# Moving the per-node edge-weight sums from one partition row to node columns through DRAM and one TensorE transpose

A Trainium2 kernel in raw Bass, reviewed for correctness before it was run.

## The reference

~~~python
import numpy as np
import jax
import jax.numpy as jnp
def _softmax(x, axis=-1):
    return jax.nn.softmax(x, axis=axis)
def _gelu(x):
    return jax.nn.gelu(x, approximate=True)
def _silu(x):
    return jax.nn.silu(x)
def _sigmoid(x):
    return jax.nn.sigmoid(x)
def _layernorm(x, axis=-1, eps=1e-05):
    m = jnp.mean(x, axis=axis, keepdims=True)
    v = jnp.var(x, axis=axis, keepdims=True)
    return (x - m) / jnp.sqrt(v + eps)
def _scatter_add(tgt, idx, src, axis=0):
    return tgt.at[idx].add(src)
def _segment_sum(src, seg, n):
    return jax.ops.segment_sum(src, seg, n)
kernel_name = 'mk_gnn_resnorm_d2_gnn_r8_118ed0'
def setup_inputs(seed: int=0):
    np.random.seed(seed)
    _w = jnp.asarray
    def _rec_inputs():
        import jax
        import jax.numpy as jnp
        _gk = jax.random.key(seed)
        x = -0.0002117 + 1 * jax.random.normal(jax.random.fold_in(_gk, 1), (6250, 256), jnp.float32)
        _s = jax.random.randint(jax.random.fold_in(_gk, 2), (50000,), 0, 6250, jnp.int32)
        _d = jax.random.randint(jax.random.fold_in(_gk, 3), (50000,), 0, 6250, jnp.int32)
        _loop = jnp.arange(6250, dtype=jnp.int32)
        src = jnp.concatenate([_s, _d, _loop])
        dst = jnp.concatenate([_d, _s, _loop])
        _o = jnp.argsort(dst, stable=True)
        src = src[_o]
        dst = dst[_o]
        edge_weight = jax.random.uniform(jax.random.fold_in(_gk, 13), (106250,), jnp.float32, 0.0, 0.999998)
        edge_weight_n2 = jax.random.uniform(jax.random.fold_in(_gk, 14), (106250,), jnp.float32, 0.0, 0.999998)
        return (x, src, dst, edge_weight, edge_weight_n2)
    x, src, dst, edge_weight, edge_weight_n2 = _rec_inputs()
    def _L0_gnn_setup():
        import jax, jax.numpy as jnp
        import numpy as np
        N_NODES = 12500
        N_EDGES = 100000
        DIM = 256
        EPS = 1e-05
        key = jax.random.key(seed)
        ks = jax.random.split(key, 12)
        H = DIM
        s = 1.0 / np.sqrt(H)
        s2 = 1.0 / np.sqrt(2 * H)
        return {'feat': jax.random.normal(ks[0], (N_NODES, DIM), dtype=jnp.float32), 'src': jax.random.randint(ks[1], (N_EDGES,), 0, N_NODES, dtype=jnp.int32), 'dst': jax.random.randint(ks[2], (N_EDGES,), 0, N_NODES, dtype=jnp.int32), 'iw': jax.random.uniform(ks[3], (N_EDGES,), dtype=jnp.float32), 'ow': jax.random.uniform(ks[4], (N_EDGES,), dtype=jnp.float32), 'gamma': jnp.ones((DIM,), jnp.float32), 'beta': jnp.zeros((DIM,), jnp.float32), 'W_in': jax.random.uniform(ks[5], (H, H), jnp.float32, -s, s), 'b_in': jax.random.uniform(ks[6], (H,), jnp.float32, -s, s), 'W_out': jax.random.uniform(ks[7], (H, H), jnp.float32, -s, s), 'b_out': jax.random.uniform(ks[8], (H,), jnp.float32, -s, s), 'W_x2i': jax.random.uniform(ks[9], (2 * H, 2 * H), jnp.float32, -s2, s2), 'b_x2i': jax.random.uniform(ks[10], (2 * H,), jnp.float32, -s2, s2), 'W_h2h': jax.random.uniform(ks[11], (H, 2 * H), jnp.float32, -s, s)}
    _L0_gnn_all = _L0_gnn_setup()
    _L0_gnn_in = {k: v for k, v in _L0_gnn_all.items() if k in ('gamma', 'beta', 'W_in', 'b_in', 'W_out', 'b_out', 'W_x2i', 'b_x2i', 'W_h2h')}
    del _L0_gnn_all
    def _L1_gnn_setup():
        import jax, jax.numpy as jnp
        import numpy as np
        N = 12500
        E = 400000
        F_IN = 256
        F_OUT = 256
        def _spmm(edge_index, edge_weight, x, n):
            dst, src = (edge_index[0], edge_index[1])
            msg = edge_weight[:, None] * x[src]
            return jax.ops.segment_sum(msg, dst, num_segments=n)
        key = jax.random.key(seed)
        k1, k2, k3, k4, k5 = jax.random.split(key, 5)
        feature = jax.random.normal(k1, (N, F_IN), dtype=jnp.float32)
        edge_index = jax.random.randint(k2, (2, E), 0, N)
        edge_weight = jax.random.uniform(k3, (E,), dtype=jnp.float32)
        stdv = 1.0 / np.sqrt(F_OUT)
        weight = jax.random.uniform(k4, (F_IN, F_OUT), dtype=jnp.float32, minval=-stdv, maxval=stdv)
        bias = jax.random.uniform(k5, (F_OUT,), dtype=jnp.float32, minval=-stdv, maxval=stdv)
        return {'feature': feature, 'edge_weight': edge_weight, 'weight': weight, 'bias': bias, 'edge_index': edge_index, 'mode': 2}
    _L1_gnn_all = _L1_gnn_setup()
    _L1_gnn_in = {k: v for k, v in _L1_gnn_all.items() if k in ('weight', 'bias')}
    del _L1_gnn_all
    return {'x': x, 'src': src, 'dst': dst, 'edge_weight': edge_weight, 'edge_weight_n2': edge_weight_n2, 'L0_gnn_gamma': _L0_gnn_in['gamma'], 'L0_gnn_beta': _L0_gnn_in['beta'], 'L0_gnn_W_in': _L0_gnn_in['W_in'], 'L0_gnn_b_in': _L0_gnn_in['b_in'], 'L0_gnn_W_out': _L0_gnn_in['W_out'], 'L0_gnn_b_out': _L0_gnn_in['b_out'], 'L0_gnn_W_x2i': _L0_gnn_in['W_x2i'], 'L0_gnn_b_x2i': _L0_gnn_in['b_x2i'], 'L0_gnn_W_h2h': _L0_gnn_in['W_h2h'], 'L1_gnn_weight': _L1_gnn_in['weight'], 'L1_gnn_bias': _L1_gnn_in['bias']}
def reference(x, src, dst, edge_weight, edge_weight_n2, L0_gnn_gamma, L0_gnn_beta, L0_gnn_W_in, L0_gnn_b_in, L0_gnn_W_out, L0_gnn_b_out, L0_gnn_W_x2i, L0_gnn_b_x2i, L0_gnn_W_h2h, L1_gnn_weight, L1_gnn_bias):
    import jax
    import jax.numpy as jnp
    def _L0_gnn_ref(feat, src, dst, iw, ow, gamma, beta, W_in, b_in, W_out, b_out, W_x2i, b_x2i, W_h2h):
        import jax, jax.numpy as jnp
        import numpy as np
        N_NODES = 12500
        N_EDGES = 100000
        DIM = 256
        EPS = 1e-05
        N = feat.shape[0]
        num_steps = 1
        mean = jnp.mean(feat, axis=0)
        var = jnp.var(feat, axis=0)
        h = (feat - mean) * jax.lax.rsqrt(var + EPS) * gamma + beta
        for _ in range(num_steps):
            feat_in = h @ W_in + b_in
            feat_out = h @ W_out + b_out
            a_in = jax.ops.segment_sum(feat_in[src] * iw[:, None], dst, num_segments=N)
            a_out = jax.ops.segment_sum(feat_out[dst] * ow[:, None], src, num_segments=N)
            a = jnp.concatenate((a_in, a_out), axis=1)
            xi = a @ W_x2i + b_x2i
            hh = h @ W_h2h
            i_i, i_n = jnp.split(xi, 2, axis=1)
            h_i, h_n = jnp.split(hh, 2, axis=1)
            input_gate = jax.nn.sigmoid(i_i + h_i)
            new_gate = jnp.tanh(i_n + h_n)
            h = new_gate + input_gate * (h - new_gate)
        return h
    def _L1_gnn_ref(feature, edge_weight, weight, bias, edge_index, mode):
        import jax, jax.numpy as jnp
        import numpy as np
        N = 12500
        E = 400000
        F_IN = 256
        F_OUT = 256
        def _spmm(edge_index, edge_weight, x, n):
            dst, src = (edge_index[0], edge_index[1])
            msg = edge_weight[:, None] * x[src]
            return jax.ops.segment_sum(msg, dst, num_segments=n)
        if mode in (1, 2):
            feature = feature - jnp.mean(feature, axis=0, keepdims=True)
        if mode == 2:
            std = jnp.std(feature, axis=0, ddof=1) + 0.0001
            feature = feature / std
        support = _spmm(edge_index, edge_weight, feature, feature.shape[0])
        output = support @ weight
        return output + bias
    edge_index = jnp.stack([src, dst])
    x = _layernorm(x + _L0_gnn_ref(x, src, dst, edge_weight, edge_weight_n2, L0_gnn_gamma, L0_gnn_beta, L0_gnn_W_in, L0_gnn_b_in, L0_gnn_W_out, L0_gnn_b_out, L0_gnn_W_x2i, L0_gnn_b_x2i, L0_gnn_W_h2h), axis=-1)
    x = _layernorm(x + _L1_gnn_ref(x, edge_weight, L1_gnn_weight, L1_gnn_bias, edge_index, 2), axis=-1)
    return x
_drawn_inputs = setup_inputs
def setup_inputs(seed=0):
    import zlib
    import numpy as np
    out = dict(_drawn_inputs(seed))
    spreads = {'L0_gnn_gamma': (1.0, 0.2), 'L0_gnn_beta': (0.0, 0.1)}
    factors = {'L0_gnn_b_x2i': 8.0}
    for name, (base, spread) in spreads.items():
        noise = np.random.default_rng([zlib.crc32(name.encode()), seed]).standard_normal(out[name].shape)
        drawn = base * np.exp(spread * noise) if base else spread * noise
        out[name] = jnp.asarray(drawn.astype(out[name].dtype))
    for name, factor in factors.items():
        out[name] = (out[name] * factor).astype(out[name].dtype)
    return out
~~~

## The kernel before

This version passed the check below.

Parts that the change does not touch are left out, as marked.

~~~python
import concourse.bass as bass
import concourse.mybir as mybir
from contextlib import ExitStack
P = 128
N, D, E = 6250, 256, 106250
NT = -(-N // P)
NTP = NT + 1
FULL = N // P
TAIL = N - FULL * P
CPG = 4
GE = CPG * P
NG = -(-(E // GE + NT) // 8) * 8
NG_PLAIN = -(-(-(-E // GE)) // 8) * 8
NC = NG * CPG
NM = NG_PLAIN * CPG
NX = NC - NM
UR = 256
NU = E // UR + NT
RW = 4
SUMS = 258
MW = 260
MROWS = NG * GE
SPAN = 6
SPANS = FULL // SPAN
FIRST = 20
GATES = 3
RING = 4
LAST_ROWS = 8
LAST_HOTS = 6
LAST_SUMS = 4
PARTS = E // GE + NT
GATHERED = NG_PLAIN
FREED = GATHERED - LAST_ROWS
UNIT_BITS = 9
FIRST_END = E // GE
EPS = 1e-5
# ... lines 37 to 39 left out
ALU = mybir.AluOpType
ACT = mybir.ActivationFunctionType
AX = mybir.AxisListType
# ... lines 43 to 56 left out
    for t in range(turn * peeled):
        step(t, t % turn)
    with engine.Fori(peeled, FULL // turn) as i:
        for s in range(turn):
            step(turn * i + s, s)
    for t in range(FULL, FULL + 1 + after):
        step(t, t % turn)
def gnn_program(nc, x, src, dst, edge_weight, edge_weight_n2, gamma, beta, w_in, b_in, w_out, b_out,
                w_x2i, b_x2i, w_h2h, w_l1, b_l1, out):
    ctx = ExitStack()
    with ctx:
        def sb(name, shape, dt=F32):
            return ctx.enter_context(nc.sbuf_tensor(name, shape, dt))
        def dram(name, shape, dt=F32):
            return nc.dram_tensor(name, shape, dt, kind="Internal").ap()
        class Semaphores(dict):
            def __missing__(self, name):
                self[name] = ctx.enter_context(nc.semaphore(name))
                return self[name]
        S = Semaphores()
        const_rows = dram("const_rows", [2, 2 * D])
        x1_table = dram("x1_table", [NT * P, D])
        group_row = dram("group_row", [NG], I32)
        records = dram("records", [NG * GE, 4])
        messages = dram("messages", [MROWS, MW])
        gate_rows = dram("gate_rows", [NT * P, 3 * D])
        node_a = sb("node_a", [P, NTP, D])
        node_c = sb("node_c", [P, NTP, MW])
        X_AT = RING * CPG * MW + 2 * NC
        COLUMNS_W = 4 * D + 7 * NC
        arena = sb("arena", [P, COLUMNS_W + X_AT + 4160])
        columns, work = arena[:, 0:COLUMNS_W], arena[:, COLUMNS_W:COLUMNS_W + X_AT + 4160]
        def area(at, shape, dt=F32):
            n = 1
            for d in shape:
                n *= d
            v = work[:, at:at + n]
            if len(shape) == 2:
                v = v.rearrange("p (a b) -> p a b", b=shape[1])
            elif len(shape) == 3:
                v = v.rearrange("p (a b c) -> p a b c", b=shape[1], c=shape[2])
            return v if dt == F32 else v.bitcast(dt)
        flat_c = node_c[:, :, :].rearrange("p t d -> p (t d)")
        def part_c(k, n=1):
            return flat_c[:, k * NC:(k + n) * NC]
        win, mask, scan, rank, half_win, half_unit, upper_half, win_b = (part_c(k) for k in range(8))
        mask_i, scan_i = mask.bitcast(I32), scan.bitcast(I32)
        win_m, scan_m, rank_m, half_win_m, upper_m = (v[:, 0:NM] for v in (win, scan, rank, half_win, upper_half))
        mask_im, scan_im = mask_i[:, 0:NM], scan_i[:, 0:NM]
        kept, rest_cnt = sb("kept", [P, NX]), sb("rest_cnt", [P, NTP // 2])
        rest_code = kept[:, :]
        rec = part_c(8, 4).rearrange("p (c k) -> p c k", k=4)
        reload = part_c(8, 4).rearrange("p (h q k) -> p h q k", h=2, k=4)
# ... lines 110 to 117 left out
        BACK_W = 2 * CPG * PARTS
# ... lines 119 to 130 left out
        dev = sb("dev", [P, 2])
        ident, ones, upper = sb("ident", [P, P]), sb("ones", [P, P]), sb("upper", [P, P])
        iota = sb("iota", [P, P])
        iota_w = sb("iota_w", [P, NTP])
# ... lines 135 to 170 left out
        tab = area(hot_at + 2048, [RING, D])
        extra = hot_at + 3584
        cx, cg, ct = (area(extra + a, [n]) for a, n in ((0, D), (D, 3 * D), (4 * D, D)))
        pair = area(hot_at + 2048, [RING, 4, MW])
        gates_in = columns[:, 8 * D:8 * D + GATES * 4 * D].rearrange("p (k n) -> p k n", k=GATES)
        ub, gb = area(2048, [2, 2 * D]), area(3072, [2, 2 * D])
        st = area(hot_at, [2, 4, P])
        node_rows = area(hot_at + 2048, [2, D])
        result = wx[:, :, :].rearrange("p k (u d) -> p (k u) d", d=D)
        xn, hn = area(hot_at + 1024, [2, D]), area(hot_at + 1536, [2, D])
        shifted = area(hot_at + 1024, [2, 2 * D])
        mean_t = area(hot_at + 2048, [2, P])
        turned = area(hot_at + 1024, [4, 2, P])
        last_hot = [hot[:, k, :, :] for k in range(2)] + [area(hot_at + 2304 + k * GE, [CPG, P]) for k in range(LAST_HOTS - 2)]
        last_rows = arena[:, BACK_W:BACK_W + LAST_ROWS * CPG * D].rearrange("p (k c) -> p k c", k=LAST_ROWS)
        assert LAST_ROWS & LAST_ROWS - 1 == 0 and BACK_W <= 4 * D + NC and BACK_W + LAST_ROWS * CPG * D <= COLUMNS_W + 2048
        assert PARTS % (4 * RING) == 0 and PARTS <= NG
        slot_row = low_tab[0:1, 0:PARTS]
        parts_i, parts_n = (area(hot_at + 4928 + k * PARTS, [PARTS])[0:1, :] for k in range(2))
        xs, xt = area(X_AT, [RING, 2 * D]), area(X_AT + 3904, [D])
        shift_t, bio_t, w_t = area(X_AT + 2048, [2, P]), area(X_AT + 2304, [4, P]), area(X_AT + 2880, [8, P])
        const_row = xs[0:1, 2:4, :]
        in_sums = node_a[:, :, :].rearrange("p t d -> p (t d)").rearrange("p (k n) -> p k n", k=2)
        low_tiles = NTP // 2
        in_w_row = flat_c[0:1, low_tiles * MW:low_tiles * MW + NTP * P]
        in_w = sb("in_w", [P, NT])
        neg_mean = in_w
        const_b = area(0, [2, 2 * D])
        def hot_flat(h):
            return hot[:, h, :, :].rearrange("p a b -> p (a b)")
        def halves(v):
            return v.rearrange("p (k n) -> p k n", k=2)
        def bank(name, n=1):
            return ctx.enter_context(nc.psum_tensor(name, [P, n * 2 * D], F32))
        banks23, banks67 = bank("ps23", 2), bank("ps67", 2)
        ps = [bank("ps0"), bank("ps1")] + [banks23[:, k * 2 * D:(k + 1) * 2 * D] for k in range(2)] + [bank("ps4"), bank("ps5")]
        ps += [banks67[:, k * 2 * D:(k + 1) * 2 * D] for k in range(2)]
        unit, picked = banks23[:, 0:NM], banks67[:, 0:NM]
        numbers_in, numbers_out = banks67[:, NM:NM + P], ps[6][:, D + P:2 * D]
        def tile_of(table, t, d=D):
            return table[:, bass.ds(t, 1), 0:d].rearrange("p o d -> p (o d)")
        def row_view(v):
            return v.rearrange("(o n) -> o n", o=1)
        edges = ((src, raw_si, "ends_loaded"), (dst, raw_di, "ends_loaded"),
                 (edge_weight, raw[2], "weight_loaded"), (edge_weight_n2, raw[3], "weight_loaded"))
        PLAIN, ALL = NG_PLAIN // RING, NG // RING
        PAIRS = NU // 2
        def pairs_of(g):
            done = [(n * PAIRS + RING * (PLAIN - FIRST) - 1) // (RING * (PLAIN - FIRST)) for n in (g - RING * FIRST, g + 1 - RING * FIRST)]
            return list(range(max(done[0], 0), min(done[1], PAIRS)))
        PACKED = NTP // 2
        LOW_BITS, WIN_BITS = 13, 6
        RANKED = 14
        CLEARED = 2 * NTP // 5
        BASES_T = 5
        LAST = PARTS
        LAST_TURNS = LAST // RING
        LOADS_W = 9 * 16
        STATS = FULL // 2 + 1
        SUMMED = FULL // (2 * RING)
        SQUARED = SUMMED + 1 + FULL // 4
        SHIFTS = SQUARED + 5
        XPAIRS = FULL // 2
        X_SHIFT = 1 + XPAIRS // RING
        PREP = RANKED
        BATCHES = -(-NT // RING)
        TURN_LAG, WEIGH_LAG, FINAL_LAG = 2, 3, 4
        def final_sum(t):
            return ps[6 + t % 2][:, 0:D]
        def whole_by(t):
            return FIRST_END + t
        def finals_of(g, lag):
            return [t for t in range(NT) if min(whole_by(t) + lag, LAST) == g]
        def batch(b):
            return range(b * RING, min((b + 1) * RING, NT))
        message_units = messages.rearrange("(n p j) c -> n p (j c)", p=P, j=UR // P)
        def units_of(engine, q):
            v = engine.value_load(pair_row[0:1, bass.ds(q, 1)]).with_bounds(min_val=0, max_val=(NU - NT) * (1 + (1 << UNIT_BITS)))
            return [(v & ((1 << UNIT_BITS) - 1)).with_bounds(min_val=0, max_val=NU - NT),
                    (v >> UNIT_BITS).with_bounds(min_val=0, max_val=NU - NT)]
        def scales_of(g):
            return [b for b in range(BATCHES) if batch(b)[-1] in finals_of(g - 1, FINAL_LAG)]
        block = ctx.enter_context(nc.Block())
        @block.sync
        def _(sp):
# ... lines 256 to 275 left out
            sp.dma_start(group_row.rearrange("(h g) -> g h", h=2), dlowi[:, :],
                         allow_slow_non_contiguous=True).then_inc(S["low_tabs"], 16)
            sp.wait_ge(S["low_tabs"], 16)
            sp.dma_start(low_tab[:, :], row_view(group_row)).then_inc(S["low_tabs"], 16)
            sp.wait_ge(S["low_tabs"], 32)
            def x_load(q, s):
# ... lines 282 to 298 left out
            def out_turn(i, first=False):
                for s in range(RING):
                    out_loads(RING * i + s, s)
                    if first and s == 1:
                        sp.wait_ge(S["prep_mm"], 4)
                        sp.dma_start(cx, x[0:P, :]).then_inc(S["cx_loaded"], 16)
                        sp.wait_ge(S["slots_ready"], 1)
                        sp.dma_start(in_w_row.rearrange("p (k d) -> p k d", d=D),
                                     zeros[0:1, :, 0:D].broadcast_to([1, NTP * P // D, D])).then_inc(S["row_cleared"], 16)
                    if s == (3 if first else 2) and is_tile(i):
                        sp.wait_ge(S["c_h"], i + 1)
                        sp.wait_ge(S["c_turned"], i + 1)
                        if isinstance(i, int) and i + 1 == FULL:
                            sp.dma_start(cx[0:TAIL, :], x[FULL * P:N, :]).then_inc(S["cx_loaded"], 16)
                        elif is_tile(i + 1):
                            sp.dma_start(cx, x[bass.ds((i + 1) * P, P), :]).then_inc(S["cx_loaded"], 16)
                    if s == 3 and is_tile(i):
                        sp.wait_ge(S["c_sum"], i + 1)
                        sp.dma_start(gate_rows[bass.ds(i * P, P), :], cg).then_inc(S["c_stored"], 16)
            out_turn(0, first=True)
            for i in range(1, FULL - 1):
                out_turn(i)
            for i in range(FULL - 1, PLAIN):
                out_turn(i)
            with sp.If(general):
                with sp.Fori(PLAIN, ALL) as i:
                    for s in range(RING):
                        out_loads(RING * i + s, s)
            for k in range(RING):
                sp.wait_ge(S[f"sent{k}"], 16 * CPG * PLAIN)
            with sp.If(general):
                for k in range(RING):
                    sp.wait_ge(S[f"sent{k}"], 16 * CPG * ALL)
            def back_load(q, k):
                need(sp, S["back_mm"], 2 * (q - RING + 1))
                need(sp, S["back_kept"], 2 * (q - RING + 1))
                units = units_of(nc.sync, q)
                for u in range(2):
                    sp.dma_start(pair[:, k, 2 * u:2 * u + 2, :].rearrange("p j c -> p (j c)"),
                                 message_units[bass.ds(units[u], 1), :, :].rearrange("o p c -> p (o c)")).then_inc(S[f"back_load{k}"], 16)
            for k in range(RING):
                back_load(k, k)
            for i in range(1, PAIRS // RING):
                for k in range(RING):
                    back_load(RING * i + k, k)
            def gates_load(t, s):
                need(sp, S["gate_sums"], t - GATES + 1)
                need(sp, S["xn_made"], t - GATES + 1)
                sp.dma_start(gates_in[:, s, 0:3 * D], gate_rows[bass.ds(t * P, P), :]).then_inc(S[f"gates_load{s}"], 16)
                if isinstance(t, int) and t == FULL:
                    sp.dma_start(gates_in[0:TAIL, s, 3 * D:4 * D], x[FULL * P:N, :]).then_inc(S[f"gates_load{s}"], 16)
                else:
                    sp.dma_start(gates_in[:, s, 3 * D:4 * D], x[bass.ds(t * P, P), :]).then_inc(S[f"gates_load{s}"], 16)
            sp.wait_ge(S["w_turned"], 1)
            sp.dma_start(w1[:, :, :], w_l1.rearrange("(k p) n -> p k n", p=P)).then_inc(S["weights"], 16)
            sp.dma_start(b1_b[:, :], row_view(b_l1).broadcast_to([P, D])).then_inc(S["weights"], 16)
            sp.wait_ge(S["c_stored"], 16 * NT)
            sp.wait_ge(S["sums_done"], 1)
            sp.dma_start(const_b.rearrange("p k n -> p (k n)"),
                         const_rows.rearrange("(o k) n -> o (k n)", o=1).broadcast_to([P, 4 * D])).then_inc(S["const_moved"], 16)
            def x1_store(k, n=SPAN):
                sp.wait_ge(S["x1_made"], k * SPAN + n)
                sp.dma_start(x1_table[bass.ds(k * (SPAN * P), n * P), :].rearrange("(t p) d -> p t d", p=P),
                             node_c[:, bass.ds(k * SPAN, n), 0:D]).then_inc(S["x1_stored"], 16)
            for t in range(3 * SPAN):
                gates_load(t, t % GATES)
            with sp.Fori(3, SPANS) as i:
                for s in range(SPAN):
                    gates_load(SPAN * i + s, s % GATES)
# ... lines 368 to 383 left out
        def _(pool):
            link = Chain(pool, S["constants"])
            nc.gpsimd.memset(ones[:, :], 1.0)
            link(nc.gpsimd.memset(ident[:, :], 0.0))
            link(nc.gpsimd.affine_select(out=ident[:, :], in_=ident[:, :], compare_op=ALU.not_equal, fill=1.0,
                                         base=0, pattern=[[-1, P]], channel_multiplier=1))
            link(nc.gpsimd.affine_select(out=upper[:, :], in_=ones[:, :], compare_op=ALU.is_gt, fill=0.0,
                                         base=0, pattern=[[1, P]], channel_multiplier=-1))
            nc.gpsimd.memset(zeros[:, :, :], 0.0)
            nc.gpsimd.memset(eps_c[:, :], EPS)
            nc.gpsimd.iota(iota[:, :], [[1, P]], base=0, channel_multiplier=0, allow_small_or_imprecise_dtypes=True)
            nc.gpsimd.iota(iota_u, [[UR, NU]], base=0, channel_multiplier=0, allow_small_or_imprecise_dtypes=True)
            nc.gpsimd.iota(pcol[:, :], [[0, 1]], base=0, channel_multiplier=1, allow_small_or_imprecise_dtypes=True)
            nc.gpsimd.iota(iota_w[:, :], [[1, NTP]], base=0, channel_multiplier=0,
                           allow_small_or_imprecise_dtypes=True).then_inc(S["constants"], 2)
            pool.wait_ge(S["flagged"], 1)
            general = nc.gpsimd.value_load(flag[0:1, 0:1], min_val=0, max_val=1)
# ... lines 401 to 480 left out
        def _(act):
# ... lines 482 to 495 left out
            for d, s in ((wio[:, :, 0:D], w_in.rearrange("(k p) n -> p k n", p=P)),
                         (wio[:, :, D:2 * D], w_out.rearrange("(k p) n -> p k n", p=P)),
                         (wx[:, :, :], w_x2i.rearrange("(k p) n -> p k n", p=P)),
                         (wh[:, :, :], w_h2h.rearrange("(k p) n -> p k n", p=P)),
                         (gamma_b[:, :], row_view(gamma).broadcast_to([P, D])),
                         (beta_b[:, :], row_view(beta).broadcast_to([P, D])),
                         (bio_b[:, 0:D], row_view(b_in).broadcast_to([P, D])),
                         (bio_b[:, D:2 * D], row_view(b_out).broadcast_to([P, D])),
                         (bx_b, row_view(b_x2i).broadcast_to([P, 2 * D]))):
                act.dma_start(d, s).then_inc(S["weights"], 16)
            act.wait_ge(S["flagged"], 1)
# ... lines 507 to 527 left out
            act.wait_ge(S["lows"], 1)
            nc.scalar.activation(ident_lines, ident[:, :], ACT.Copy)
            nc.scalar.activation(place_lines, raw_place, ACT.Copy).then_inc(S["weights_copied"], 1)
            for i in range(1, X_SHIFT):
# ... lines 532 to 583 left out
            out_messages(0, 1)
            out_turn(0, True, first=True)
            for i in range(1, NT):
                out_turn(i, True)
            for i in range(NT, PLAIN):
                out_turn(i, False)
# ... lines 590 to 605 left out
            back_ids = back_id.rearrange("p (n j) -> p n j", j=2)
            act.wait_ge(S["w_turned"], 1)
            act.wait_ge(S["back_load0"], 32)
            nc.scalar.activation(columns[:, 0:BACK_W].rearrange("p (a b) -> p a b", b=D),
# ... lines 610 to 704 left out
        def _(pe):
            pe.wait_ge(S["constants"], 5)
            pe.wait_ge(S["widest"], 1)
            nc.tensor.matmul(ps[6][:, 0:1], ones[:, :], widest[:, :], start=True, stop=True).then_inc(S["widest"], 1)
            def place_sums(ready, done):
                pe.wait_ge(ready, 1)
                nc.tensor.matmul(ps[6][:, 0:NTP], upper[:, :], cnt[:, :], start=True, stop=True)
                nc.tensor.matmul(ps[6][:, P:P + NTP], ones[:, :], cnt[:, :], start=True, stop=True).then_inc(done, 1)
            pe.wait_ge(S["flagged"], 1)
            general = nc.tensor.value_load(flag[0:1, 0:1], min_val=0, max_val=1)
# ... lines 715 to 717 left out
            with pe.If(general):
                for n in range(8):
                    if n:
                        pe.wait_ge(S["re_copied"], n)
                    for j in range(CPG):
                        last = nc.tensor.transpose(ps[6][:, j * P:(j + 1) * P], by_chunk(raw[n // 2])[:, n % 2, j, :], ident[:, :])
                    last.then_inc(S["re_turned"], 1)
                place_sums(S["re_counted"], S["re_sums"])
                pe.wait_ge(S["re_copied"], 9)
                for j in range(CPG):
                    last = nc.tensor.transpose(ps[6][:, j * P:(j + 1) * P], by_chunk(raw[0])[:, 1, j, :], ident[:, :])
                last.then_inc(S["re_turned"], 1)
            pe.wait_ge(S["edges_final"], 1)
            def turn(to, v, half, turned):
                for j in range(CPG):
                    last = nc.tensor.transpose(to[:, j * P:(j + 1) * P], by_chunk(v)[:, half, j, :], ident[:, :])
                last.then_inc(turned, 1)
            for n in range(2):
# ... lines 736 to 758 left out
            def x_sum(i, s):
                pe.wait_ge(S[f"xs_loaded{s}"], 16 * i)
                nc.tensor.matmul(ps[0][:, :], ones[:, :], xs[:, s, :], start=isinstance(i, int) and i == 1 and s == 0, stop=False).then_inc(S["x_used"], 1)
            def x_square_sum(i, s):
                pe.wait_ge(S["x_sq"], RING * (i - X_SHIFT) + s - 1)
                nc.tensor.matmul(ps[1][:, :], ones[:, :], xs[:, (s - 2) % RING, :], start=isinstance(i, int) and i == X_SHIFT and s == 2,
                                 stop=False).then_inc(S["x_sq_used"], 1)
            def first_square_sums(i, s):
                if s >= 2:
                    x_square_sum(i, s)
            def last_square_sums(i, s):
                if s < 2:
                    x_square_sum(i, s)
                elif s == 2:
                    pe.wait_ge(S["x_sq"], XPAIRS + 1)
                    nc.tensor.matmul(ps[1][:, 0:D], ones[0:TAIL, :], xs[0:TAIL, 0, 0:D], start=False, stop=True).then_inc(S["x_sq_used"], 1)
            in_turn(0)
            in_turn(1, x_sum)
            for i in range(2, 1 + XPAIRS // RING):
                in_turn(i, x_sum)
            pe.wait_ge(S["xt_loaded"], 16)
            nc.tensor.matmul(ps[0][:, 0:D], ones[0:TAIL, :], xt[0:TAIL, :], start=False, stop=True).then_inc(S["x_sum"], 1)
            in_turn(X_SHIFT, first_square_sums)
            def tile_sums():
                pe.wait_ge(S["counted"], 2)
                nc.tensor.matmul(ps[6][0:1, 0:NU], ones[0:NT, 0:1], mask[0:NT, 0:NU], start=True, stop=True)
                nc.tensor.matmul(ps[2][0:1, 0:FREED], ones[0:NT, 0:1], mask[0:NT, NU:NU + FREED], start=True, stop=True)
                nc.tensor.matmul(ps[3][0:1, 0:PARTS], ones[0:NT, 0:1], scan[0:NT, 0:PARTS], start=True, stop=True).then_inc(S["place_sums"], 1)
            for i in range(X_SHIFT + 1, RANKED - 1):
                in_turn(i, x_square_sum)
# ... lines 789 to 793 left out
            def turn_affine():
                pe.wait_ge(S["x_var"], 3)
                for k in range(2):
                    nc.tensor.transpose(ps[0][:, k * P:(k + 1) * P], scale_b[:, k * P:(k + 1) * P], ident[:, :])
                for k in range(2):
                    last = nc.tensor.transpose(ps[0][:, (2 + k) * P:(3 + k) * P], mean_b[:, k * P:(k + 1) * P], ident[:, :])
                last.then_inc(S["affine_turned"], 1)
            def shift_products():
# ... lines 802 to 806 left out
                for to, c in ((ps[3], 0), (ps[0], D)):
                    for k in range(2):
                        for m in range(2):
                            last = nc.tensor.transpose(to[:, (2 * k + m) * P:(2 * k + m + 1) * P],
                                                       wio[:, k, c + m * P:c + (m + 1) * P], ident[:, :])
                last.then_inc(S["prep_mm"], 1)
            def turn_biases():
                pe.wait_ge(S["biases"], 1)
                for k in range(4):
                    last = nc.tensor.transpose(ps[1][:, k * P:(k + 1) * P], bio_b[:, k * P:(k + 1) * P], ident[:, :])
                last.then_inc(S["prep_mm"], 1)
            def weight_products(c):
# ... lines 819 to 836 left out
            def spread_places(g, to):
                need(pe, S["out_hot"], g)
                p, h = g % P, g // P
                nc.tensor.matmul(to[:, :], ident_lines[:, p:p + 1].broadcast_to([P, P]), place_lines[:, h * GE:(h + 1) * GE],
                                 start=True, stop=True).then_inc(S["places_spread"], 1)
            def out_mm(g, h, hots=None):
                pe.wait_ge(S[f"out_load{g % RING}"], (g // RING + 1) * 16)
# ... lines 844 to 846 left out
                for j in range(CPG):
                    b = ps[2 * h + j // 2]
                    last = nc.tensor.matmul(b[:, (j % 2) * D:(j % 2 + 1) * D], hots[:, j * P:(j + 1) * P],
                                            tab[:, g % RING, :], start=True, stop=True)
                last.then_inc(S["out_mm"], 1)
            def out_turn(i, tiles, first=False):
                for s in range(RING):
# ... lines 854 to 867 left out
                    if s == 0 and tiles:
# ... lines 869 to 871 left out
                        for k in range(2):
                            last = nc.tensor.transpose(ps[4][:, (2 + k) * P:(3 + k) * P], cx[:, k * P:(k + 1) * P], ident[:, :])
                        last.then_inc(S["c_turned"], 1)
                    if s == 1 and tiles:
# ... lines 876 to 880 left out
                    if g + 2 < NG_PLAIN:
                        spread_places(g + 2, ps[5])
                    elif NG_PLAIN <= g < NG - 1:
                        spread_places(g + 1, ps[5])
            pe.wait_ge(S["weights_copied"], 5)
            pe.wait_ge(S["base_chain"], 3 * PACKED + 1)
            spread_places(0, ps[6])
            in_mm(FIRST - 1, 0)
            out_mm(0, 0, hot_ahead)
            spread_places(1, ps[6])
            in_mm(FIRST - 1, 1)
            in_mm(FIRST - 1, 2)
            out_mm(1, 1, hot_flat(0))
            in_mm(FIRST - 1, RING - 1)
            pe.wait_ge(S["in_added"], RING * FIRST)
            out_turn(0, True, first=True)
            for i in range(1, NT):
                out_turn(i, True)
            for i in range(NT, PLAIN):
                out_turn(i, False)
            with pe.If(general):
                spread_places(NG_PLAIN, ps[5])
                for i in range(PLAIN, ALL):
                    out_turn(i, False)
            pe.wait_ge(S["w_summed"], 2)
            nc.tensor.matmul(ps[6][:, 0:NU], ones[0:1, :], bx_b[0:1, 0:NU], start=True, stop=True).then_inc(S["w_turned"], 1)
            for t in range(NT):
                last = nc.tensor.matmul(ps[4][:, t:t + 1], in_w_row[:, t * P:(t + 1) * P], ones[0:1, 0:1], start=True, stop=True)
            last.then_inc(S["w_turned"], 1)
            def back_mm(q, k):
                pe.wait_ge(S["back_hot"], q + 1)
                for u in range(2):
                    need(pe, S["back_added"], 2 * q + u - 3)
                    for j in range(2):
                        last = nc.tensor.matmul(ps[2 * (k % 2) + u][:, 0:SUMS], hot_b[k][:, 2 * u + j, :],
                                                pair[:, k, 2 * u + j, 0:SUMS], start=j == 0, stop=j == 1)
                    last.then_inc(S["back_mm"], 1)
            for q in pairs_of(RING * FIRST):
                back_mm(q, q % RING)
            pe.wait_ge(S["w_summed"], 3)
            in_mm(FIRST, 0)
            for g in range(RING * FIRST + 1, NG_PLAIN):
                in_mm(g // RING, g % RING)
                for q in pairs_of(g):
                    back_mm(q, q % RING)
            with pe.If(general):
                with pe.Fori(PLAIN, ALL) as i:
                    in_turn(i)
            def gates_step(t, s):
                if is_tile(t):
                    pe.wait_ge(S["e_rows"], t + 1)
                    need(pe, S["e_out"], t - 1)
                    for k in range(2):
                        last = nc.tensor.transpose(ps[s % 2][:, k * P:(k + 1) * P], node_rows[:, s % 2, k * P:(k + 1) * P], ident[:, :])
                    last.then_inc(S["e_turned"], 1)
                if is_tile(t - 1):
                    r, b = 1 - s % 2, 2 + (s - 1) % 3
                    pe.wait_ge(S["e_out"], t)
                    need(pe, S["gate_sums"], t - 3)
                    for k in range(4):
                        last = nc.tensor.matmul(ps[b][:, :], st[:, r, k, :], wx[:, k, :], start=k == 0, stop=k == 3)
                    last.then_inc(S["e_mm"], 1)
            over_tiles(pe, gates_step, 1, turn=SPAN)
            def x1_sums(i, s):
                pe.wait_ge(S["x1_made"], NT)
                t = 2 * (RING * i + s)
                nc.tensor.matmul(ps[6][:, :], ones[:, :], node_c[:, t:t + 2, 0:D], start=t == 0, stop=False)
            def last_x1_sum():
                nc.tensor.matmul(ps[6][:, 0:D], ones[0:TAIL, :], node_c[0:TAIL, FULL, 0:D], start=False, stop=True).then_inc(S["x1_sum"], 1)
            def pair_sum(k, s, first=False):
                pe.wait_ge(S["x1_sq"], k + 1)
                nc.tensor.matmul(ps[7][:, :], ones[:, :], shifted[:, s, :], start=first, stop=False).then_inc(S["x1_sq_used"], 1)
            def last_pair_sum(k, s):
                pe.wait_ge(S["x1_sq"], k + 1)
                nc.tensor.matmul(ps[7][:, 0:D], ones[0:TAIL, :], shifted[0:TAIL, s, 0:D], start=False, stop=True).then_inc(S["x1_sq_used"], 1)
            def second_turn(i, after=None):
                for s in range(RING):
# ... lines 958 to 986 left out
            for k in range(2):
                nc.tensor.transpose(ps[6][:, k * P:(k + 1) * P], mean_b[:, k * P:(k + 1) * P], ident[:, :])
                last = nc.tensor.transpose(ps[7][:, k * P:(k + 1) * P], scale_b[:, k * P:(k + 1) * P], ident[:, :])
            last.then_inc(S["d_turned"], 1)
            second_turn(SQUARED + 3)
# ... lines 992 to 995 left out
            def turn_final(t):
# ... lines 997 to 999 left out
                for k in range(2):
                    last = nc.tensor.transpose(ps[4 + t % 2][:, k * P:(k + 1) * P], node_a[:, t, k * P:(k + 1) * P], ident[:, :])
                last.then_inc(S["e_turned"], 1)
            def final(t):
# ... lines 1004 to 1025 left out
        def _(dve):
            link = Chain(dve, S["dve_chain"])
            V = nc.vector
# ... lines 1029 to 1300 left out
            dve.wait_ge(S["sums_cleared"], 2)
            in_turn(0, first=True)
            for i in range(1, X_SHIFT):
                in_turn(i, in_order(rank_steps(3 * i - 3) + rank_steps(3 * i - 2) + rank_steps(3 * i - 1)))
            x_mean()
            RANKS_X = 3 * (X_SHIFT - 1)
# ... lines 1307 to 1330 left out
            def tile_ends():
                link(V.tensor_tensor(diag[:, :], ends[:, :], ident[:, 0:NTP], ALU.mult))
                link(V.tensor_reduce(endcol[:, :], diag[:, :], AX.X, ALU.add))
                link(V.tensor_copy(dwini[:, 0:1], endcol[:, :]))
# ... lines 1335 to 1406 left out
            def add_weights(i, s):
# ... lines 1408 to 1410 left out
                for k in range(2):
                    need(dve, S["w_added"], g + k)
                    o = in_w_row[:, bass.ds(lows[k], P)]
                    V.tensor_tensor(o, o, ps[4][0:1, k * P:(k + 1) * P], ALU.add).then_inc(S["w_added"], 1)
            def out_hots(i, s, numbers=numbers_out, hots=None):
# ... lines 1416 to 1472 left out
            dve.wait_ge(S["row_cleared"], 16)
            out_turn(0, True, first=True)
            main_slots(RING * CPG, NM)
            for i in range(1, NT):
                out_turn(i, True)
            n = PLAIN - NT
            for i in range(n):
# ... lines 1480 to 1482 left out
            with dve.If(general):
# ... lines 1484 to 1497 left out
                turn_slots(Chain(dve, S["re_base"], 4 * NTP + 7), slot[:, NM:NC], rest_code, code, free)
                out_turn(PLAIN, False, first=True)
                with dve.Fori(PLAIN + 1, ALL) as i:
                    out_turn(i, False)
# ... lines 1502 to 1505 left out
            dve.wait_ge(S["w_added"], NG_PLAIN)
            dve.sem_inc(S["w_summed"], 1)
            iota_ps = ps[7][:, 0:P]
            link(V.tensor_copy(iota_ps, iota[:, :]))
# ... lines 1510 to 1542 left out
                    rel_pair(after[0])
                if g + 1 < NG_PLAIN:
                    hot_in(g + 1, (g + 1) % RING, iota_ps)
                if after:
                    hot_pair(after[0])
            four, in_lows = [], []
            def add_pair(q):
                if q % 2 == 0:
                    four[:] = windows(q // 2, range(4))
                for u in range(2):
                    add_back(q, q % RING, u, four[2 * (q % 2) + u])
            def hot_pair(q):
                hot_back(q, q % RING)
            tiles_i = bio_b[0:1, 0:NU].bitcast(I32)
            for u in range(4):
                last = V.tensor_scalar(tiles_i.rearrange("p (n u) -> p n u", u=4)[:, :, u], four_wins[:, :], WIN_BITS * u,
                                       (1 << WIN_BITS) - 1, ALU.logical_shift_right, ALU.bitwise_and)
            link(last)
            link(V.tensor_copy(bx_b[0:1, 0:NU], tiles_i))
            link(V.tensor_scalar(bx_b[0:1, 0:NU], bx_b[0:1, 0:NU], float(P), None, ALU.mult))
            dve.sem_inc(S["w_summed"], 1)
            hot_in(RING * FIRST, 0, iota_ps)
            dve.wait_ge(S["w_turned"], 1)
            for q in pairs_of(RING * FIRST):
                rel_pair(q)
                hot_pair(q)
            dve.wait_ge(S["w_turned"], 2)
            V.tensor_copy(in_w[:, :], ps[4][:, 0:NT]).then_inc(S["w_summed"], 1)
            V.memset(node_c[:, low_tiles:NTP, :], 0.0).then_inc(S["sums_zeroed"], 1)
            dve.wait_ge(S["sums_zeroed"], n + 1)
            for g in range(RING * FIRST, NG_PLAIN):
                both(g)
            for q in pairs_of(NG_PLAIN - 1):
                add_pair(q)
            with dve.If(general):
                in_start(PLAIN)
                in_turn(PLAIN, first=True, numbers=iota_ps)
                with dve.Fori(PLAIN + 1, ALL - 1) as i:
                    in_turn(i, numbers=iota_ps)
                in_turn(ALL - 1, last=True, numbers=iota_ps)
                in_end(ALL)
                dve.wait_ge(S["in_added"], NG)
            dve.wait_ge(S["in_added"], NG_PLAIN)
            dve.wait_ge(S["back_added"], NU)
            dve.sem_inc(S["sums_done"], 1)
            dve.wait_ge(S["back_kept"], 2 * PAIRS)
            tiles_of = parts_i.bitcast(I32)
            for u in range(4):
                last = V.tensor_scalar(tiles_of.rearrange("p (n u) -> p n u", u=4)[:, :, u], part_wins[:, :], WIN_BITS * u,
                                       (1 << WIN_BITS) - 1, ALU.logical_shift_right, ALU.bitwise_and)
            link(last)
            link(V.tensor_copy(parts_n, tiles_of))
            for k in range(PARTS // P):
                c = slice(k * P, (k + 1) * P)
                last = V.scalar_tensor_tensor(parts_n[:, c], iota[0:1, :], float(k * P + 1), parts_n[:, c], ALU.add, ALU.subtract)
            link(last)
            link(V.tensor_copy(slot_row, parts_n))
            dve.wait_ge(S["const_moved"], 32)
            def stats(y, t, s):
# ... lines 1602 to 1610 left out
            def gates_step(t, s):
                r = 1 - s
                if is_tile(t - 1):
# ... lines 1614 to 1617 left out
                    u = ps[2 + ((now[0][1] if now[0] else t) - 1) % 3][:, :]
                    chain(V.scalar_tensor_tensor(u, const_b[:, 0, :], in_w[:, bass.ds(t - 1, 1)], u, ALU.mult, ALU.add))
                    chain(V.scalar_tensor_tensor(u, const_b[:, 1, :], node_c[:, bass.ds(t - 1, 1), D], u, ALU.mult, ALU.add))
                    b = (now[0][1] - 1 if now[0] else t - 1) % GATES
# ... lines 1622 to 1826 left out
_INS = ["x", "src", "dst", "edge_weight", "edge_weight_n2", "L0_gnn_gamma", "L0_gnn_beta", "L0_gnn_W_in",
        "L0_gnn_b_in", "L0_gnn_W_out", "L0_gnn_b_out", "L0_gnn_W_x2i", "L0_gnn_b_x2i", "L0_gnn_W_h2h",
        "L1_gnn_weight", "L1_gnn_bias"]
def kernel(**inputs):
# ... lines 1831 to 1836 left out
    for name in _INS:
        a = _np.ascontiguousarray(inputs[name])
        arrays[f"in_{name}"] = a
        args.append(nc.dram_tensor(f"in_{name}", a.shape, _mybir.dt.from_np(a.dtype), kind="ExternalInput").ap())
    args.append(nc.dram_tensor("out_0", (N, D), _mybir.dt.float32, kind="ExternalOutput").ap())
# ... lines 1842 to 1845 left out
~~~

## The change

The summed edge weights lie in `in_w_row` on partition 0 and are needed as `in_w`, with nodes on partitions and one column per tile. Instead of 49 one-column matmuls before the second aggregation phase, the SP queue stores the row to `weight_row` and loads it back as a 49 by 128 block in the no longer needed `upper`. TensorE turns that block with one transpose at group `WEIGHTS_AT`, and VectorE copies it to `in_w` two groups later. This takes the small matmuls and one PE/DVE handshake off the critical path.

~~~diff
--- before.py
+++ after.py
@@ -79,8 +79,9 @@
         group_row = dram("group_row", [NG], I32)
         records = dram("records", [NG * GE, 4])
         messages = dram("messages", [MROWS, MW])
         gate_rows = dram("gate_rows", [NT * P, 3 * D])
+        weight_row = dram("weight_row", [NT * P])
         node_a = sb("node_a", [P, NTP, D])
         node_c = sb("node_c", [P, NTP, MW])
         X_AT = RING * CPG * MW + 2 * NC
         COLUMNS_W = 4 * D + 7 * NC
@@ -193,8 +194,9 @@
         in_sums = node_a[:, :, :].rearrange("p t d -> p (t d)").rearrange("p (k n) -> p k n", k=2)
         low_tiles = NTP // 2
         in_w_row = flat_c[0:1, low_tiles * MW:low_tiles * MW + NTP * P]
         in_w = sb("in_w", [P, NT])
+        weight_tiles = upper[0:NT, :]
         neg_mean = in_w
         const_b = area(0, [2, 2 * D])
         def hot_flat(h):
             return hot[:, h, :, :].rearrange("p a b -> p (a b)")
@@ -223,8 +225,9 @@
         RANKED = 14
         CLEARED = 2 * NTP // 5
         BASES_T = 5
         LAST = PARTS
+        WEIGHTS_AT = RING * (FIRST + 3)
         LAST_TURNS = LAST // RING
         LOADS_W = 9 * 16
         STATS = FULL // 2 + 1
         SUMMED = FULL // (2 * RING)
@@ -323,8 +326,10 @@
             with sp.If(general):
                 with sp.Fori(PLAIN, ALL) as i:
                     for s in range(RING):
                         out_loads(RING * i + s, s)
+            sp.wait_ge(S["w_summed"], 1)
+            sp.dma_start(row_view(weight_row), in_w_row[:, 0:NT * P]).then_inc(S["row_kept"], 16)
             for k in range(RING):
                 sp.wait_ge(S[f"sent{k}"], 16 * CPG * PLAIN)
             with sp.If(general):
                 for k in range(RING):
@@ -337,8 +342,10 @@
                     sp.dma_start(pair[:, k, 2 * u:2 * u + 2, :].rearrange("p j c -> p (j c)"),
                                  message_units[bass.ds(units[u], 1), :, :].rearrange("o p c -> p (o c)")).then_inc(S[f"back_load{k}"], 16)
             for k in range(RING):
                 back_load(k, k)
+            sp.wait_ge(S["row_kept"], 16)
+            sp.dma_start(weight_tiles, weight_row.rearrange("(t p) -> t p", p=P)).then_inc(S["row_back"], 16)
             for i in range(1, PAIRS // RING):
                 for k in range(RING):
                     back_load(RING * i + k, k)
             def gates_load(t, s):
@@ -903,11 +910,8 @@
                 for i in range(PLAIN, ALL):
                     out_turn(i, False)
             pe.wait_ge(S["w_summed"], 2)
             nc.tensor.matmul(ps[6][:, 0:NU], ones[0:1, :], bx_b[0:1, 0:NU], start=True, stop=True).then_inc(S["w_turned"], 1)
-            for t in range(NT):
-                last = nc.tensor.matmul(ps[4][:, t:t + 1], in_w_row[:, t * P:(t + 1) * P], ones[0:1, 0:1], start=True, stop=True)
-            last.then_inc(S["w_turned"], 1)
             def back_mm(q, k):
                 pe.wait_ge(S["back_hot"], q + 1)
                 for u in range(2):
                     need(pe, S["back_added"], 2 * q + u - 3)
@@ -916,14 +920,16 @@
                                                 pair[:, k, 2 * u + j, 0:SUMS], start=j == 0, stop=j == 1)
                     last.then_inc(S["back_mm"], 1)
             for q in pairs_of(RING * FIRST):
                 back_mm(q, q % RING)
-            pe.wait_ge(S["w_summed"], 3)
             in_mm(FIRST, 0)
             for g in range(RING * FIRST + 1, NG_PLAIN):
                 in_mm(g // RING, g % RING)
                 for q in pairs_of(g):
                     back_mm(q, q % RING)
+                if g == WEIGHTS_AT:
+                    pe.wait_ge(S["row_back"], 16)
+                    nc.tensor.transpose(ps[7][:, P:P + NT], weight_tiles, ident[0:NT, 0:NT]).then_inc(S["w_turned"], 1)
             with pe.If(general):
                 with pe.Fori(PLAIN, ALL) as i:
                     in_turn(i)
             def gates_step(t, s):
@@ -1565,14 +1571,16 @@
             dve.wait_ge(S["w_turned"], 1)
             for q in pairs_of(RING * FIRST):
                 rel_pair(q)
                 hot_pair(q)
-            dve.wait_ge(S["w_turned"], 2)
-            V.tensor_copy(in_w[:, :], ps[4][:, 0:NT]).then_inc(S["w_summed"], 1)
+            dve.wait_ge(S["row_kept"], 16)
             V.memset(node_c[:, low_tiles:NTP, :], 0.0).then_inc(S["sums_zeroed"], 1)
             dve.wait_ge(S["sums_zeroed"], n + 1)
             for g in range(RING * FIRST, NG_PLAIN):
                 both(g)
+                if g == WEIGHTS_AT + 2:
+                    dve.wait_ge(S["w_turned"], 2)
+                    link(V.tensor_copy(in_w[:, :], ps[7][:, P:P + NT]))
             for q in pairs_of(NG_PLAIN - 1):
                 add_pair(q)
             with dve.If(general):
                 in_start(PLAIN)
~~~

## The check

The check is the build for the chip, then a run in the instruction-level simulator with its race detector on. The run must end, and the outputs must be finite and agree with the reference within bounds. The ways it can end:

A. it passes
B. a data race: two accesses to the same memory (SBUF, PSUM or DRAM) that nothing orders, a PSUM bank conflict among them
C. a semaphore race: a wait that different increments can meet, or an increment or clear that is not ordered with a wait and can change what the wait sees
D. deadlock or hang: instructions wait on each other for ever, whether the build finds the cycle, the simulator stops, or the run times out
E. NaN or inf turns up in an output or on the way
F. wrong values: finite, but they differ from the reference by more than the check allows
G. a read of memory that was never written or still holds another tile's data, or an access out of bounds
H. the build refuses the kernel: no space, an operand or instruction that the hardware rules do not allow, or a check of the builder such as low-precision accumulation
I. the chip stops the program with an error

## The review, before the run

Constants: NT=49, NG_PLAIN=208, RING*FIRST=80, WEIGHTS_AT=4*23=92, PAIRS=232.

**Row store.** VectorE adds into `in_w_row` and counts each add on `w_added`. It waits for `NG_PLAIN` of them before `dve.sem_inc(S["w_summed"], 1)`, and SP waits for that value. The row was cleared over NTP*P=6400 words, and the DMA reads 6272 of them, so nothing unwritten is read. The later `V.memset(node_c[:, low_tiles:NTP, :], 0.0)` overwrites the row, but `dve.wait_ge(S["row_kept"], 16)` orders it after the store. Safe.

**DRAM round trip.** The reload waits for `row_kept` at 16, the full count of the only DMA on that semaphore. The shapes agree: 6272 words become [49, 128]. Safe.

**Reuse of `upper`.** The visible readers are the `place_sums` matmuls, whose `done` increments precede the VectorE work leading to `w_summed`. The DMA write is ordered after them by that chain.

**Deadlock.** SP's wait on `w_summed` comes after all its `out_loads`, and VectorE needs nothing later from SP to reach it. `back_load` for q=0..3 needs at most 0 from PE, so `row_back` arrives without PE progress. PE's added wait at g=92 is only on that DMA. VectorE waits for `w_turned` 2 after `both(94)`, when PE can already have reached 92. No cycle is visible.

**Counts.** `w_turned` reaches 1 at the `bx_b` matmul and 2 at the transpose. `w_summed` now ends at 2, and the only visible wait for 3 is removed. That wait protected `ps[4]` until the old `in_w` copy, which no longer reads `ps[4]`. Safe.

**Transpose.** [49,128] with a 49 by 49 identity gives [128,49], and element (p,t) is `weight_row[t*P+p]`, the layout the gate step reads. It is fp32 and fits in one bank. Clearing the bank's written-bits leaves the iota data intact. `link` orders the copy to `in_w`.

**Least trusted: the bank of the transpose output.** The destination is `ps[7][:, P:P+NT]`, columns 128..176. `iota_ps = ps[7][:, 0:P]` is in the same bank on the same 128 partitions. VectorE reads it on every trip but the last through `hot_in(g + 1, (g + 1) % RING, iota_ps)`. The columns are disjoint, but the Trainium skill's PSUM page says a TensorE write and a VectorE access collide per bank and 32-partition quadrant, whatever the address. All four quadrants are shared here.

What orders the two? Before the transpose, PE has done `in_mm` for group 92 and `back_mm` for q=22 and 23, and has waited for `row_back`. Those depend on the one-hots already made for group 92. They do not depend on `hot_in(93)` or `hot_in(94)`, which VectorE runs in `both(92)` and `both(93)`. The one-hots have four ring slots, so VectorE can be ahead of PE.

In the other direction, VectorE's first wait for the transpose is `dve.wait_ge(S["w_turned"], 2)`, after `both(94)`. Waiting for group 92's products does not help, because the transpose is issued after them. An add waiting for group 93's products would be ordered behind it, but that is too late for the read in `hot_in(93)`.

The old code used `ps[4]`, with a `w_summed` handshake before `in_mm` touched that bank again. Elsewhere the visible code keeps a bank with one engine at a time, as in `need(pe, S["back_added"], 2 * q + u - 3)`. The new write breaks that rule. It would pass only if the detector compares addresses rather than banks, or if hidden lines of `both` order the two engines.

A 0.23, B 0.65, C 0.02, D 0.03, E 0.01, F 0.02, G 0.01, H 0.02, I 0.01

Forecast: B

## The result

The version failed with a data race.

~~~text
PsumBankConflict: PSUM bank conflict (core 0): DVE READ(ps67) and the earlier PE WRITE(ps67) both use PSUM bank 3, partitions 0-31, and nothing orders them: the earlier instruction is PE instruction #3038 and engine DVE is only synchronized with PE instructions through #3029. Two engines may not access one 2048-byte PSUM bank within the same 32-partition quadrant at the same time, reads included and whether or not their bytes overlap (here partitions 0-127 on PE and 0-127 on DVE): the bank is one single-ported RAM per partition and the hardware does not arbitrate. On trn2 the NEFF runs to completion and NRT reports TRAINIUM_NC_ERROR_TYPE_PSUM_COLLISION (NRT_EXEC_COMPLETED_WITH_ERR, code 1004), a colliding read can return corrupted data and a colliding Activation or DVE write is mostly dropped; measured for every pairing of a PE write, an Activation read or write and a DVE read or write in one block, clean across quadrants and across banks. Order the two with a semaphore wait, or put them on different banks. (neuron-cc's scheduler fences such pairs, in a pass concourse does not run; Tile serializes the accesses to each PSUM bank.)
Prior Instruction I-37227 :  PE Matmult wait:S[row_back]>=16 out=[dt.float32@ps67_set+640:[[1024, 128], [1, 49]]] in=[dt.float32@ident_set:[[128, 49], [1, 49]], dt.float32@upper_set:[[128, 49], [1, 128]]] start_tensor_calc=True stop_tensor_calc=True is_transpose=True tile_size=(64, 128) tile_position=(0, 0)  update:S[w_turned]++1
Current Instruction I-59255 : DVE TensorTensor wait:S[in_mm]>=92 out=[dt.float32@arena_set+12864:[[18560, 128], [1, 512]]] in=[dt.float32@ps67_set+512:[[1024, 128], [0, 4], [1, 128]], dt.float32@arena_set+3444:[[18560, 128], [1, 4], [0, 128]]] op=AluOpType.is_equal  update:S[in_hot]++1
~~~

## The repair

A later version passed the same check. Against the failing version:

~~~diff
--- before.py
+++ after.py
@@ -917,24 +917,25 @@
                     need(pe, S["back_added"], 2 * q + u - 3)
                     for j in range(2):
                         last = nc.tensor.matmul(ps[2 * (k % 2) + u][:, 0:SUMS], hot_b[k][:, 2 * u + j, :],
                                                 pair[:, k, 2 * u + j, 0:SUMS], start=j == 0, stop=j == 1)
                     last.then_inc(S["back_mm"], 1)
             for q in pairs_of(RING * FIRST):
                 back_mm(q, q % RING)
             in_mm(FIRST, 0)
             for g in range(RING * FIRST + 1, NG_PLAIN):
+                if g == WEIGHTS_AT:
+                    pe.wait_ge(S["row_back"], 16)
+                    pe.wait_ge(S["in_added"], g - 1)
+                    nc.tensor.transpose(ps[4][:, D:D + NT], weight_tiles, ident[0:NT, 0:NT]).then_inc(S["w_turned"], 1)
                 in_mm(g // RING, g % RING)
                 for q in pairs_of(g):
                     back_mm(q, q % RING)
-                if g == WEIGHTS_AT:
-                    pe.wait_ge(S["row_back"], 16)
-                    nc.tensor.transpose(ps[7][:, P:P + NT], weight_tiles, ident[0:NT, 0:NT]).then_inc(S["w_turned"], 1)
             with pe.If(general):
                 with pe.Fori(PLAIN, ALL) as i:
                     in_turn(i)
             def gates_step(t, s):
                 if is_tile(t):
                     pe.wait_ge(S["e_rows"], t + 1)
                     need(pe, S["e_out"], t - 1)
                     for k in range(2):
                         last = nc.tensor.transpose(ps[s % 2][:, k * P:(k + 1) * P], node_rows[:, s % 2, k * P:(k + 1) * P], ident[:, :])
@@ -1570,22 +1571,22 @@
             hot_in(RING * FIRST, 0, iota_ps)
             dve.wait_ge(S["w_turned"], 1)
             for q in pairs_of(RING * FIRST):
                 rel_pair(q)
                 hot_pair(q)
             dve.wait_ge(S["row_kept"], 16)
             V.memset(node_c[:, low_tiles:NTP, :], 0.0).then_inc(S["sums_zeroed"], 1)
             dve.wait_ge(S["sums_zeroed"], n + 1)
             for g in range(RING * FIRST, NG_PLAIN):
+                if g == WEIGHTS_AT:
+                    dve.wait_ge(S["in_mm"], g + 1)
+                    link(V.tensor_copy(in_w[:, :], ps[4][:, D:D + NT]))
                 both(g)
-                if g == WEIGHTS_AT + 2:
-                    dve.wait_ge(S["w_turned"], 2)
-                    link(V.tensor_copy(in_w[:, :], ps[7][:, P:P + NT]))
             for q in pairs_of(NG_PLAIN - 1):
                 add_pair(q)
             with dve.If(general):
                 in_start(PLAIN)
                 in_turn(PLAIN, first=True, numbers=iota_ps)
                 with dve.Fori(PLAIN + 1, ALL - 1) as i:
                     in_turn(i, numbers=iota_ps)
                 in_turn(ALL - 1, last=True, numbers=iota_ps)
                 in_end(ALL)
~~~

## Which parts matter

Each of these was run through the same check:

- only the part of the repair at lines 926 to 926 (from `in_mm(g // RING, g % RING)`) of the failing version: failed with a data race, as before
- only the part of the repair at lines 929 to 931 (from `if g == WEIGHTS_AT:`) of the failing version: deadlocked ("DeadlockException: Deadlock detected! / simulate(): machine quiescent with 22 timeline(s) still parked — deadlock: /   core 0 I-13540: parked on SemWait { wait: SyncWait { sync_type: semaphore, id: 176, ant_name: Some("in_mm"), wait_mode: sem_ge_imm, wait_value: Some(97), wait_reg: None }, receive_overhead_ns: 8 }")
- only the part of the repair at lines 1579 to 1582 (from `both(g)`) of the failing version: failed with a data race, as before
- the repair without its part at lines 926 to 926 (from `in_mm(g // RING, g % RING)`) of the failing version: failed with a semaphore race ("SemaphoreRace: The program ends on core 0 but no engine of the core is ordered after these semaphore increments. Wait for each on core 0 before the program ends (a plain Pool drain also waits for Pool's own DMAs): /   semaphore $144 row_back: SP (I-2256) (incremented it to 16)")
- the repair without its part at lines 929 to 931 (from `if g == WEIGHTS_AT:`) of the failing version: failed with a data race, as before
- the repair without its part at lines 1579 to 1582 (from `both(g)`) of the failing version: gave wrong values ("output 0 (6250, 256): relative error 6.139e-02 (under 2e-2 is asked for); farthest at (3153, 44): -0.15943968296051025 for 0.37318864464759827")

## Why

The fault is the destination of the moved transpose: `nc.tensor.transpose(ps[7][:, P:P + NT], weight_tiles, ident[0:NT, 0:NT])`. `ps[7]` is the second half of `banks67`, so it starts at column 512, and the output starts at 640. The tool prints `ps67_set+640` for the PE write. In the same bank, VectorE keeps `iota_ps = ps[7][:, 0:P]` and reads it for the one-hots through `hot_in(g + 1, (g + 1) % RING, iota_ps)`. That read is printed as `ps67_set+512`. The columns are disjoint, but the bank and all 128 partitions are shared.

Nothing orders the two. On PE the transpose stands after `in_mm(g // RING, g % RING)` for g = 92 and after the pairs of that trip. `pairs_of(92)` gives pairs 22 and 23, so eight `back_mm` matmuls lie between.

VectorE's reported `is_equal` carries `wait:S[in_mm]>=92`. Group g's product brings the count to g + 1, as the repair's `dve.wait_ge(S["in_mm"], g + 1)` also assumes. A wait for 92 therefore covers groups up to 91. Even 93 would cover only group 92, which PE issues before the transpose.

The tool says VectorE is synchronized through PE #3029 and that the transpose is #3038. The eight numbers between fit the eight matmuls, if only matmuls are numbered there. In that case #3029 is the last matmul of group 92, and VectorE had already met a wait beyond the printed 92. The one explicit wait for the transpose, `dve.wait_ge(S["w_turned"], 2)`, comes after `both(94)`. The read's second operand, `arena_set+3444`, is `4 * D + 2 * NC + CPG * 93`, which points to group 93, made by `hot_in` in `both(92)`. The layout lines and the body of `hot_in` are omitted, so this is an inference.

The repair has three parts, and the runs show that all three are needed.

- **Insertion before `in_mm`.** The transpose goes to `ps[4][:, D:D + NT]`, after `pe.wait_ge(S["in_added"], g - 1)`. Alone, the run still races, because the old transpose is still there. With only this part missing, no transpose is left and no engine waits for `row_back`, so the run stops with the semaphore race.
- **Removal of the old transpose.** This takes PE's write out of the iota bank. Alone, it deadlocks. `w_turned` stays at 1 from the `bx_b` matmul, and VectorE's later wait for 2, after `both(94)`, has no increment left to meet it. With only this part missing, the race remains.
- **VectorE's copy.** It now reads `ps[4]` after `in_mm` reaches 93. PE issues the transpose before group 92's product, so this count covers the transpose too. Alone, the run still races on `ps[7]`. With only this part missing, VectorE copies columns of `ps[7]` that no transpose filled, and the relative error is 6.139e-02.

This is a cure. The iota bank no longer takes this PE write. On `ps[4]`, PE waits for earlier adds before it writes, and VectorE waits for a later PE product before it reads.

The evidence does not settle whether `in_added` at `g - 1` is the least wait that suffices, since that line was not run apart from its part. The next reuse of `ps[4]` depends on omitted lines of `in_mm`; that it is ordered rests on the repaired version passing.

The added lines that store and reload `weight_row`, and the wait on `row_kept`, are unchanged by the repair and do not touch PSUM.

## On a chip

The fault could do harm on a chip: the Trainium skill's PSUM page says that a TensorE write and a VectorE read overlapping in one bank and quadrant raise `PSUM_COLLISION`, end with status 1004 and can return wrong data, even at disjoint columns. A corrupted read here could spoil a one-hot and with it a group's sums. No chip run is shown, so how often the two would overlap in time is unknown.

## The review in hindsight

The review forecast B and named the right write, the right read and the right bank. The deciding step was to set `ps[7][:, P:P+NT]` beside `iota_ps = ps[7][:, 0:P]` and apply the rule per bank and quadrant instead of per column. It then observed that "Waiting for group 92's products does not help, because the transpose is issued after them". The report bears this out: VectorE was ordered behind PE through #3029 only, short of the transpose at #3038.

The review also named the reads as `hot_in(93)` and `hot_in(94)`, although the waits inside `hot_in` are omitted. The printed operand offset points to group 93, so the report agrees with it. One step is less well supported: "The one-hots have four ring slots". A wait for 92 ahead of group 93 covers group 91's product, which would fit two slots in use. That wait does not order the read against the transpose either, so the verdict does not change.

## What to carry to other kernels

When a TensorE output moves to a new PSUM place, list everything else kept in that 2 KiB bank, long-lived constants included, and check the order against each of their readers and writers. Disjoint columns do not help within a quadrant. A wait on an earlier product of the same engine does not cover an instruction issued after it; issuing the new instruction before a product that the reader waits for orders that read behind it, but its order against earlier accesses to the bank must still be checked. Move the write, its waits and the consumer's copy together: applying only some of them here gave the same race, a deadlock, a semaphore race or wrong values.
